# A change to a kernel

A Trainium2 kernel in Tile. Each change is traced through the code before it is run; then its result is given, and at the end why.

## The inputs

From the reference program:

~~~python
kernel_name = 'mk_xattn_ffn_d4_seqx_r4_9437e5'
~~~

The reference program's inputs, by name, type and shape:

~~~text
x: float32 [16, 256, 256]
ctx_1024: float32 [16, 256, 256]
mask_BxS2_ik0: int32 [16, 256]
L0_xattn_Wq: float32 [256, 256]
L0_xattn_Wk: float32 [256, 256]
L0_xattn_Wv: float32 [256, 256]
L0_ffn_Wg: float32 [8, 256]
L0_ffn_ln_scale: float32 [8, 256]
L0_ffn_ln_bias: float32 [8, 256]
L0_ffn_W1: float32 [8, 256, 64]
L0_ffn_b1: float32 [8, 64]
L0_ffn_W2: float32 [8, 64, 256]
L0_ffn_b2: float32 [8, 256]
L1_xattn_w_q: float32 [256, 256]
L1_xattn_w_kv: float32 [256, 512]
L1_xattn_w_proj: float32 [256, 256]
L1_xattn_b_proj: float32 [256]
L1_xattn_g_x: float32 [256]
L1_xattn_b_x: float32 [256]
L1_xattn_g_kv: float32 [256]
L1_xattn_b_kv: float32 [256]
L1_ffn_Wg: float32 [256, 16]
L1_ffn_W1: float32 [16, 256, 1024]
L1_ffn_A1: float32 [16, 256, 16]
L1_ffn_B1: float32 [16, 16, 1024]
L1_ffn_W2: float32 [16, 1024, 256]
L1_ffn_A2: float32 [16, 1024, 16]
L1_ffn_B2: float32 [16, 16, 256]
L2_xattn_Wq: float32 [256, 256]
L2_xattn_bq: float32 [256]
L2_xattn_Wk: float32 [256, 256]
L2_xattn_bk: float32 [256]
L2_xattn_Wv: float32 [256, 256]
L2_xattn_bv: float32 [256]
L2_xattn_Wo: float32 [256, 256]
L2_xattn_bo: float32 [256]
L2_ffn_ln1_w: float32 [256]
L2_ffn_c_attn_w: float32 [256, 768]
L2_ffn_c_proj_w: float32 [256, 256]
L2_ffn_ln2_w: float32 [256]
L2_ffn_router_w: float32 [256, 8]
L2_ffn_w1: float32 [256, 4096]
L2_ffn_w2: float32 [4096, 256]
L3_xattn_g1: float32 [256]
L3_xattn_b1: float32 [256]
L3_xattn_g2: float32 [256]
L3_xattn_b2: float32 [256]
L3_xattn_Wq: float32 [256, 512]
L3_xattn_Wkv: float32 [256, 1024]
L3_xattn_Wout: float32 [512, 256]
L3_xattn_bout: float32 [256]
L3_ffn_weight: float32 [256, 256]
L3_ffn_bias: float32 [256]
~~~

## The kernel

This version passes the check below. Parts that the changes do not touch are left out, as marked.

~~~python
from contextlib import ExitStack, contextmanager
import ml_dtypes
import numpy as np
import concourse.bass as bass
import concourse.tile as tile
from concourse import bass_isa, mybir
F32 = mybir.dt.float32
BF16 = mybir.dt.bfloat16
BF = ml_dtypes.bfloat16
I32 = mybir.dt.int32
U32 = mybir.dt.uint32
AF = mybir.ActivationFunctionType
# ... lines 13 to 16 left out
P = 128
B = 16
S = 256
D = 256
NI = S // P
NC = D // P
# ... lines 23 to 25 left out
MASK_FILL = -1e9
# ... lines 27 to 29 left out
def bcast(ap, axis, n):
    ap = ap.unsqueeze(axis)
    shape = list(ap.shape)
    shape[axis] = n
# ... lines 34 to 36 left out
class Stack:
    def __init__(self, ctx, tc, aps):
        self.ctx, self.tc, self.nc, self.a = ctx, tc, tc.nc, aps
        pool = lambda name, bufs, **kw: ctx.enter_context(tc.tile_pool(name=name, bufs=bufs, **kw))
        self.keep = pool("keep", 1)
        self.aw = pool("aw", 1)
        self.small = pool("small", 2)
        self.uid = 0
        self.dram = pool("dram", 1, space=bass.MemoryType.DRAM)
        self.x, self.ready, self.chores = [], None, []
        self.fetches, self.puts = [], []
        self.sides, self.ps_side = [], None
    def side(self, n=10**6, keep=0):
        for _ in range(min(n, len(self.sides) - keep)):
            self.sides.pop(0)()
    def side_sums(self):
        if self.ps_side is not None:
            return self.tile(self.ps_side, [P, 2, S], "side")
# ... lines 55 to 60 left out
    def psum(self, big, out, one):
        with ExitStack() as ctx:
            pool = lambda name, bufs: ctx.enter_context(
                self.tc.tile_pool(name=self.name(name), bufs=bufs, space=bass.MemoryType.PSUM)
# ... lines 65 to 67 left out
    def tile(self, pool, shape, tag, dtype=F32):
        return pool.tile(shape, dtype, tag=tag, name=self.name(tag))
    def constants(self):
# ... lines 71 to 85 left out
        self.vs = []
        for n in range(3):
            v = self.tile(self.keep, [P, NI, 16, 32], f"v{n}")
            nc.gpsimd.memset(v, 1.0)
            self.vs.append(v)
# ... lines 91 to 98 left out
    def loaded(self, key, shape, dtype=F32):
        t = self.tile(self.keep, shape, key, dtype)
        self.nc.scalar.dma_start(t, self.a[key])
        return t
    def load_rows(self, first, behind):
        nc = self.nc
        for b in range(first, behind):
            t = self.tile(self.keep, [P, NI, D], f"x{b}")
            nc.sync.dma_start(t, self.a["x"][b].rearrange("(i p) d -> p i d", p=P))
            self.x.append(t)
    def context(self, pool, b):
        t = self.tile(pool, [P, NI, D], "ctx")
        self.nc.sync.dma_start(t, self.a["ctx_1024"][b].rearrange("(i p) d -> p i d", p=P))
        return t
    def column(self, pool, key, n):
        t = self.tile(pool, [P, n], key)
        self.nc.sync.dma_start(t, self.a[key])
        return t
    def row(self, pool, key, n=D):
        t = self.tile(pool, [1, n], key)
        self.nc.sync.dma_start(t, self.a[key])
        return t
    def row_all(self, pool, key, n=D):
        t = self.tile(pool, [P, n], key)
        self.nc.sync.dma_start(t, self.a[key].partition_broadcast(P))
        return t
    def matrix(self, pool, src, tag, n):
        t = self.tile(pool, [P, src.shape[0] // P, n], tag)
        self.nc.sync.dma_start(t, src.rearrange("(c p) n -> p c n", p=P))
        return t
# ... lines 129 to 147 left out
    def centred(self, pool, src, mv, r, tag):
        t = self.tile(pool, [P, NI, D], tag)
# ... lines 150 to 156 left out
    def transposed(self, src, dst, scale=None, shift=None, ps=None):
        nc = self.nc
        if ps is None:
            ps = self.tile(self.ps_1, [P, NC, S], "ps1")
# ... lines 161 to 165 left out
        if scale is None:
            nc.scalar.copy(dst, ps)
            return
        for c in range(NC):
            nc.scalar.activation(
                dst[:, c, :], ps[:, c, :], AF.Identity,
                bias=0.0 if shift is None else shift[:, c : c + 1], scale=scale[:, c : c + 1],
            )
    PLANS = {
        "L0": (
            "pv3-1 r-2 turn_x+2 neg1+0",
            "q0+2 quotients1-1 r-2",
            "r-2 turn_c+2 pv0+0 load+4",
            "negT1+0 k0+2 q1+2",
            "pv1+0 r-2 x_stats+3",
            "turn_o-1 neg0+1 k1+2 v0+2 r-2",
            "pv2+0 x_norm+3 negT0+1",
            "quotients0+0 chores+0 v1+2 r-1",
        ),
        "L1": (
            "results+3 r-2 pv3-1",
            "results+3 quotients1-1 results+3 neg1+0 r-2 load+2 q0+2",
            "r-2 negT1+0",
            "q1+2 pv0+0",
            "x_stats+3 pv1+0 neg0+1",
            "turn_o-1 r-2 r-2 negT0+1",
            "pv2+0 p0-1 quotients0+0 x_norm+3",
            "p1-1 r-1 chores+0 turn_x+3",
        ),
        "L2": (
            "pv3-1 results+3 turn_x+2",
            "neg1+0 q+2 results+3 results+3",
            "negT1+0 x_stats+3 load+2 pv0+0",
            "quotients1-1",
            "pv1+0 x_norm+3 neg0+1",
# ... lines 201 to 204 left out
        "L2f": (
            "pv3-1 turn_x+2 r-2",
            "q0+2 r-2 quotients1-1 neg1+0 turn_c+2",
            "r-2 pv0+0",
            "negT1+0 k0+2 q1+2",
            "x_stats+3 pv1+0 k1+2 neg0+1 r-2",
            "turn_o-1 negT0+1 v0+2 r-2 quotients0+0",
            "inner-1 pv2+0 p0-1 x_norm+3",
            "p1-1 r-1 chores+0 v1+2",
        ),
    }
    def attention16(self, plan, *, after=None, **how):
        nc, tc = self.nc, self.tc
        self.how = how
        plan = [[(p[:-2], int(p[-2:])) for p in step.split()] for step in self.PLANS[plan]]
        with ExitStack() as ctx:
            pool = lambda name, bufs: ctx.enter_context(
                tc.tile_pool(name=self.name(name), bufs=bufs, reuse_waits="tile")
            )
            self.att1, self.att, self.att3 = pool("a1", 1), pool("a2", 2), pool("a3", 3)
            self.pTs, self.att6 = pool("a4", 4), pool("a6", 6)
            ctx.enter_context(self.psum(*how.get("banks", (2, 1, 3))))
            self.own, self.inner = how.get("own", False), how.get("inner", False)
            self.is_causal, self.masked = how.get("causal", False), how.get("masked", False)
# ... lines 229 to 234 stand in the diff
                if "rows" in how:
                    how["rows"]()
                self.ps_spare, self.v_free = (self.ps_big, "psb"), (2,)
                if self.ready:
# ... lines 239 to 259 stand in the diff
                                if jobs:
                                    if at(it + 1):
                                        self.in_step(at(it + 1), s)
                                    jobs.pop(0)()
                    for go in self.fetches:
                        go()
                    self.fetches = []
                while self.puts:
                    self.puts.pop(0)()
        self.ready = None
    def in_step(self, wm, s):
        t, e, jj = s // 4, s // 2 % 2, s % 2
        self.nc.gpsimd.tensor_copy(self.spot, wm["max"][0:1, t, 0, 2 * (1 - jj), e, 0:1])
    def do_load(self, w):
        b, dma = w["b"], self.nc.sync.dma_start
        if self.ahead:
            w["k"] = self.tile(self.att3, [P, 2, S], "k")
            dma(w["k"], self.ahead.k[b])
            w["v"] = self.vs[b % 3]
            dma(w["v"], self.ahead.v[b])
            if self.masked:
                w["fill"] = self.tile(self.att3, [P, 2, S], "fill", BF16)
                dma(w["fill"], self.ahead.fill[b])
        elif not self.own and b > 1:
            w["ctx"] = self.context(self.att, b)
    def do_r(self, w):
        if self.after is not None:
            if "after" not in w:
                w["after"] = self.after(w["b"], w.get("inner", self.x[w["b"]]))
# ... lines 289 to 292 left out
                w["results"] = self.ready.combine(w["b"])
            for _ in range(3):
                next(w["results"], None)
    def do_x_stats(self, w):
        w["mv"] = self.mean_var(self.att6, self.x[w["b"]], "x")
        w["xr"] = self.rstd(self.att, w["mv"], "x", self.how.get("q_twice", False))
        if self.inner:
            w["r"] = self.rstd(self.att6, w["mv"], "y")
    def do_x_norm(self, w):
        xs, o_add = self.x[w["b"]], self.how.get("o_add")
        w["xn"] = self.centred(self.att, xs, w["mv"], w["xr"], "xn")
        if o_add is not None:
            self.nc.gpsimd.tensor_tensor(xs, xs, bcast(o_add, 1, NI), ALU.add)
    def do_turn_x(self, w):
        w["xT"] = self.tile(self.att1, [P, NC, S], "xT")
        self.transposed(w["xn"], w["xT"], self.how.get("q_scale"), self.how.get("q_shift"))
    def do_turn_c(self, w):
        w["cT"] = w["xT"]
        if not self.own:
            w["cT"] = self.tile(self.att1, [P, NC, S], "cT")
            self.transposed(w["ctx"], w["cT"])
    def do_q(self, w, t=None):
        if t is None:
# ... lines 316 to 322 stand in the diff
            return
        q, qo = self.tile(self.att3, [P, 2, S], "q"), self.tile(self.att3, [P, 2, S], "qo")
        w["q"] = q, qo
        if "q_add" in how:
            nc.vector.tensor_tensor(q, ps, bcast(how["q_add"], 2, S), ALU.add)
            nc.scalar.activation(qo, q, AF.Copy, scale=self.odd)
        elif how.get("relu"):
            nc.vector.tensor_scalar(q, ps, 0.0, None, ALU.max)
            nc.vector.tensor_scalar(qo, ps, 0.0, self.odd, ALU.max, ALU.mult)
        else:
            nc.vector.tensor_copy(q, ps)
            nc.scalar.activation(qo, ps, AF.Copy, scale=self.odd)
    def do_k(self, w, t):
        nc, how = self.nc, self.how
        ps = self.half(w, "psk", how["wk"], w["cT"], t)
        if t == 0:
            return
        k = w["k"] = self.tile(self.att3, [P, 2, S], "k")
        if how.get("relu"):
            nc.scalar.activation(k, ps, AF.Relu)
        else:
            nc.scalar.copy(k, ps)
    def half(self, w, key, m, src, t):
        if t == 0:
            w[key] = self.tile(self.ps_1, [P, 2, S], "ps1")
        for c in range(NC):
            self.nc.tensor.matmul(
                w[key][:, t, :], m[:, c, t * P : (t + 1) * P], src[:, c, :], start=c == 0, stop=c == NC - 1
            )
        return w[key]
    def half_of_rows(self, w, key, src, m, i):
        if i == 0:
            w[key] = self.tile(self.ps_1, [P, NI, D], "ps1")
        for c in range(NC):
            self.nc.tensor.matmul(
                w[key][:, i, :], src[:, c, i * P : (i + 1) * P], m[:, c, :], start=c == 0, stop=c == NC - 1
            )
        return w[key]
    def do_v(self, w, i):
        nc, how = self.nc, self.how
# ... lines 363 to 369 stand in the diff
            nc.scalar.activation(into, part, AF.Relu)
        else:
            nc.scalar.copy(into, part)
    def scores(self, we, wm, s):
        nc, causal, masked, scale = self.nc, self.is_causal, self.masked, self.how["scale"]
        t, e, jj = s // 4, s // 2 % 2, s % 2
        rows = lambda j: slice(32 * j, 32 * j + (32 if e else 16))
        group = lambda j: slice(32 * j, 32 * j + 32)
        if we:
            pe = self.tile(self.ps_big, [P, 2, NI, S], "psb")
        if wm:
            pm = self.tile(self.ps_big, [P, 2, NI, S], "psb")
        for i in range(NI):
            at = slice(i * P, (i + 1) * P)
            for u in range(2):
                if we:
                    j = 2 * jj + u
                    q, k = we["q"][e], we["k"]
                    lo = i * P if causal else 0
                    nc.tensor.matmul(
                        pe[:, u, i, lo:S], k[rows(j), t, at], q[rows(j), t, lo:S], start=True, stop=False
                    )
                if wm:
# ... lines 393 to 395 left out
                    nc.tensor.matmul(
                        pm[:, u, i, 0:hi], q[rows(j), t, at], k[rows(j), t, 0:hi], start=True,
                        stop=not (causal or masked),
                    )
                if we:
                    j = 2 * jj + u
                    sel = self.sel[:, e, :] if not masked else we["fill"][:, e, at]
# ... lines 403 to 411 left out
            if wm and causal:
                for g in range(4):
                    for u in range(2):
                        rows_of = group(2 * (1 - jj) + u)
                        nc.tensor.matmul(
                            pm[:, u, i, at], self.parts[rows_of, g], self.causal[rows_of, g], start=False, stop=g == 3
                        )
        if we:
            pT = self.tile(self.pTs, [P, 2, NI, S], "pT")
            we["pT", s] = pT
            if not causal:
                nc.scalar.activation(pT, pe, AF.Exp, scale=scale)
            else:
                for i in range(NI):
                    nc.scalar.activation(
                        pT[:, :, i, i * P : S], pe[:, :, i, i * P : S], AF.Exp, scale=scale
# ... lines 428 to 451 left out
    def do_negT(self, w, t):
        nc = self.nc
        ps = self.tile(self.ps_1, [P, S], "ps1", BF16)
        for i in range(NI):
            nc.tensor.transpose(ps[:, i * P : (i + 1) * P], self.negs[t][:, i, :], self.ident_b)
        negT = self.tile(self.att3, [P, S], f"negT{t}", BF16)
        nc.scalar.copy(negT, ps)
        w.setdefault("negT", {})[t] = negT
    def do_pv(self, w, g):
# ... lines 461 to 473 left out
        if e == 1:
            uT = self.tile(self.att1, [P, 2, S], "uT")
            nc.scalar.copy(uT, po)
            w["uT", t] = uT
    def do_quotients(self, w, t):
        nc = self.nc
        if t == 0:
            w["o"] = self.tile(self.att1, [P, NI, D], "o")
        ps = self.tile(self.ps_1, [P, NI, 2, P], "ps1")
# ... lines 483 to 490 left out
    def do_turn_o(self, w):
        if "wo" not in self.how:
            self.nc.vector.tensor_tensor(self.x[w["b"]], self.x[w["b"]], w["o"], ALU.add)
            return
        w["oT"] = self.tile(self.att1, [P, NC, S], "oT")
        self.transposed(w["o"], w["oT"])
    def do_inner(self, w):
        if self.inner:
            w["inner"] = self.centred(self.att, self.x[w["b"]], w["mv"], w["r"], "inner")
    def do_p(self, w, i=None):
        if i is None:
            self.do_p(w, 0)
            return self.do_p(w, 1)
        if "wo" not in self.how:
            return
        ps = self.half_of_rows(w, "pso", w["oT"], self.how["wo"], i)
        if i == 1:
            rows = w.get("inner", self.x[w["b"]])
            self.nc.vector.tensor_tensor(rows, ps, rows, ALU.add)
    def weights16(self, name, out=True):
        keys = ("wq", "wk", "wv") + (("wo",) if out else ())
        return {k: self.matrix(self.aw, self.a[name + k], k, D) for k in keys}
# ... lines 513 to 522 left out
    def attention64(self, *, after, **how):
        nc, tc = self.nc, self.tc
        self.how, self.after = how, after
        plan = [[(p[:-2], int(p[-2:])) for p in step.split()] for step in self.PLAN64]
        with ExitStack() as ctx:
            pool = lambda name, bufs, **kw: ctx.enter_context(
                tc.tile_pool(name=self.name(name), bufs=bufs, reuse_waits="tile", **kw)
# ... lines 530 to 533 left out
            with tc.manual_schedule(engines=ALL):
                work = [{"b": b, "P": {}, "PT": {}, "oT": None} for b in range(B)]
                at = lambda b: work[b] if 0 <= b < B else None
# ... lines 537 to 557 left out
    def load64(self, w, t):
        ahead, dma = self.how["ahead"], self.nc.sync.dma_start
# ... lines 560 to 582 left out
        w["xT"] = self.tile(self.att1, [P, NC, S], "xT")
        self.transposed(w["xn"], w["xT"], self.how["q_scale"], self.how["q_shift"])
    def half64(self, m, src, t):
        ps = self.tile(self.ps_1, [P, 2, S], "ps1")
# ... lines 587 to 610 left out
        p, pm = self.tile(self.pTs, [P, 2, NI, S], "P"), w.pop(("pm", t))
# ... lines 612 to 638 left out
        po = self.tile(self.ps_1, [P, S], "ps1")
# ... lines 640 to 646 left out
    def p64(self, w, i):
        nc, xs, wo = self.nc, self.x[w["b"]][:, i, :], self.how["wo"]
        ps = self.tile(self.ps_1, [P, D], "ps1")
# ... lines 650 to 653 left out
        return {k: self.tile(pool, [P, 4 if k == "wo" else NC, D if k == "wo" else HN * HD], k) for k in ("wq", "wk", "wv", "wo")}
    def loads64(self, w, name):
        return [
            lambda k=k: self.nc.sync.dma_start(w[k], self.a[name + k].rearrange("(c p) n -> p c n", p=P)) for k in w
        ]
    def layer0(self):
        nc, tc, a = self.nc, self.tc, self.a
        with ExitStack() as ctx:
            own = ctx.enter_context(tc.tile_pool(name="l0", bufs=1))
            w = self.weights16("L0_", out=False)
            r = Routed(self, own, e=8, k=1, run=8, hidden=64, gate="L0_wg", tag="L0")
            t = {}
            def weights(one):
# ... lines 667 to 669 left out
                for key in ("ls", "lb"):
                    t[key] = self.tile(one, [P, NC, 8], key)
                    nc.sync.dma_start(t[key], a["L0_" + key].rearrange("(c p) e -> p c e", p=P))
# ... lines 673 to 676 left out
            def scaled(one):
                both = self.tile(one, [P, 8, NC * 64 + 1], "w1b")
                nc.vector.memset(both, 0.0)
                for c in range(NC):
                    nc.vector.tensor_tensor(
                        both[:, :, c * 64 : (c + 1) * 64], t["w1"][:, c], bcast(t["ls"][:, c], 2, 64), ALU.mult
                    )
                ps = self.tile(self.ps_1, [64, 8], "ps1")
# ... lines 685 to 690 left out
                nc.vector.tensor_tensor(both[0:64, :, NC * 64], ps, t["b1"], ALU.add)
                nc.sync.dma_start(r.w1.rearrange("(e p) n -> p e n", p=P), both)
            def after(b, rows):
                mv = self.mean_var(self.att, rows, "i")
                rs = self.rstd(self.att, mv, "i", True)
                yield
                xn = self.centred(self.att, rows, mv, rs, "rn")
                yield
                yield from r.route(self.att, b, xn)
            self.begin1()
            with tc.tile_pool(name="l0w", bufs=1) as one:
                load = lambda first: lambda: self.load_rows(first, min(first + 4, B))
                clear, *zeros = r.clear(one)
                self.chores += [load(4), r.constants, clear, r.begin, lambda: weights(one), load(8)]
                self.chores += [load(12), self.load1, *zeros]
# ... lines 706 to 708 left out
                self.attention16("L0", relu=True, scale=0.25, after=after, later=self.ahead1, rows=lambda: self.load_rows(1, 4), **w)
            self.next_weights = {k: self.matrix(self.aw, a["L1_" + k], k, D) for k in ("wq", "wo")}
            with self.low_rank1():
                r.experts(AF.Gelu, head=(14, 10), each=1, keep=10, sides=True)
    def begin1(self):
        self.held1 = ExitStack()
        self.right = lambda name, bufs, held=self.held1: held.enter_context(
            self.tc.tile_pool(name=name, bufs=bufs, side="right")
        )
        one, a = self.right("l1a", 1), self.a
        w = {k: self.tile(one, [P, NC, D], k) for k in ("wk", "wv")}
        scale, shift = self.tile(one, [P, 2], "gkv"), self.tile(one, [P, 2], "bkv")
        def load1():
            for k in ("wk", "wv"):
                self.nc.sync.dma_start(w[k], a["L1_" + k].rearrange("(c p) n -> p c n", p=P))
            self.nc.sync.dma_start(scale, a["L1_gkv"])
            self.nc.sync.dma_start(shift, a["L1_bkv"])
        self.load1 = load1
        self.ahead1 = Ahead(self, self.right, "L1", **w, norm=True, scale=scale, shift=shift, masked=True)
    @contextmanager
    def low_rank1(self):
        nc, a = self.nc, self.a
        own = self.right("l1", 1)
        r = self.routed1 = Routed(self, own, e=16, k=4, run=4, hidden=1024, gate="L1_wg", tag="L1")
        with ExitStack() as held:
            lora = self.right("lora", 3, held)
            def load(e):
                def go():
                    nc.sync.dma_start(r.w2[:, e], a["L1_w2"][e].rearrange("(f p) d -> p f d", p=P))
                return go
            def low_rank(e, half):
                at = slice(half * 512, half * 512 + 512)
                t = {}
                def read():
# ... lines 743 to 745 left out
                    nc.sync.dma_start(t["w1"], a["L1_w1"][e, :, at].rearrange("(c p) f -> p c f", p=P))
# ... lines 747 to 771 left out
            pieces, self.sides = self.sides, []
            pieces.insert(6, r.begin)
            sums = [low_rank(e, half) for e in range(4) for half in range(2)]
            self.sides += [sums[0][0], sums[1][0]]
            for n, (_, first, second) in enumerate(sums):
                if n % 2 == 0:
                    self.sides.append(load(n // 2))
                self.sides += [*pieces[:2], *(read for read, *_ in sums[n + 2 : n + 3]), first, second]
                del pieces[:2]
            self.sides += pieces
            yield
    def layer1(self):
        r, w = self.routed1, self.next_weights
        with self.held1:
            self.held2 = ExitStack()
            pool = lambda name, bufs: self.held2.enter_context(self.tc.tile_pool(name=name, bufs=bufs))
            one = pool("l2x", 1)
            kv = {k: self.matrix(self.aw, self.a["L2_" + k], k, D) for k in ("wk", "wv")}
            self.ahead2 = Ahead(
                self, pool, "L2", **kv, k_add=self.column(one, "L2_bk", 2), v_add=self.row_all(one, "L2_bv")
            )
            with self.tc.tile_pool(name="l1x", bufs=1) as own:
                col = lambda key: self.column(own, key, 2)
                def after(b, rows):
                    mv = self.mean_var(self.att, rows, "i")
                    rs = self.rstd(self.att, mv, "i")
                    yield
                    xn = self.centred(self.att, rows, mv, rs, "rn")
                    yield
                    yield from r.route(self.att, b, xn)
                self.attention16(
                    "L1", scale=0.25, q_twice=True, q_scale=col("L1_gx"), q_shift=col("L1_bx"), masked=True,
                    o_add=self.row_all(own, "L1_bo"), after=after, ahead=self.ahead1, later=self.ahead2, **w,
# ... lines 805 to 823 stand in the diff
            )
            def load(e):
                def go():
                    at = slice(e * 512, e * 512 + 512)
                    nc.sync.dma_start(r.w2[:, e], a["L2f_w2"][at, :].rearrange("(f p) d -> p f d", p=P))
                return go
            self.chores += [r.constants, *(load(e) for e in range(3)), r.begin, *(load(e) for e in range(3, 8)), *loads]
            def after(b, rows):
                mv = self.mean_var(self.att, rows, "i")
                rs = self.rstd(self.att, mv, "i")
                yield
                xn = self.centred(self.att, rows, mv, rs, "rn")
# ... lines 836 to 852 stand in the diff
        with self.held3, self.tc.tile_pool(name="l3", bufs=1) as own:
            col = lambda key: self.column(own, key, 2)
            def after(b, rows):
                mv = self.mean_var(self.att, rows, "i")
                rs = self.rstd(self.att, mv, "i")
                yield
                xn = self.centred(self.att, rows, mv, rs, "rn")
                yield
                xnT = self.xnT[:, b]
                self.transposed(xn, xnT)
                yield
                nc.vector.tensor_reduce(
                    self.x_maxes[:, b : b + 1], xnT, AX.XY, ALU.max, apply_absolute_value=True
                )
                yield
            self.attention64(
                after=after, scale=0.125, q_scale=col("L3_g1"), q_shift=col("L3_b1"),
                o_add=self.row_all(own, "L3_bo"), ahead=self.ahead3, **w,
            )
    def fp8_scale(self, pool, sums, amax, tag):
        nc = self.nc
        row = self.tile(sums, [P, 2, S], "ps1")[0:1, 0, 0:P]
        nc.tensor.transpose(row, amax, self.ident)
# ... lines 876 to 882 left out
    def fp8_rounded(self, pool, src, s, s20, dst, n):
        nc = self.nc
        t, big = self.tile(pool, [P, NC, n], "t8"), self.tile(pool, [P, NC, n], "big8")
        nc.scalar.activation(big, src, AF.Copy, scale=s20)
        nc.scalar.activation(t, src, AF.Copy, scale=s)
# ... lines 888 to 892 left out
    def layer3(self, out, w):
        nc, tc = self.nc, self.tc
        with ExitStack() as ctx:
            pool = lambda name, bufs: ctx.enter_context(tc.tile_pool(name=name, bufs=bufs, reuse_waits="tile"))
            one = pool("q1", 1)
            self.xnT, self.x_maxes = self.tile(one, [P, B, NC, S], "xnT"), self.tile(one, [P, B], "x_maxes")
            wt, bias = self.tile(one, [P, NC, D], "w"), self.tile(one, [3, D], "bias")
# ... lines 900 to 902 left out
            wq = self.tile(one, [P, NC, D], "wq8", BF16)
            def scaled(sums, values, tag):
                n = values.shape[-1]
                ps = self.tile(sums, [P, 2, S], "ps1")[:, 0, 0:n]
                nc.tensor.matmul(ps, self.ones, values, start=True, stop=True)
                all_ = self.tile(one, [P, n], tag + "all")
# ... lines 909 to 911 left out
            def load():
                nc.sync.dma_start(wt, self.a["L3_w"].rearrange("(c p) n -> p c n", p=P))
            def rounded():
                w_max = self.tile(one, [P, 1], "w_max")
                nc.vector.tensor_reduce(w_max, wt, AX.XY, ALU.max, apply_absolute_value=True)
                s, inv = self.fp8_scale(one, self.ps_1, w_max, "w")
                both = self.tile(one, [1, 2], "wboth")
                nc.vector.tensor_copy(both[:, 0:1], s)
                nc.vector.tensor_scalar(both[:, 1:2], s, 2.0 ** 20, None, ALU.mult)
                both = scaled(self.ps_1, both, "w")
                self.fp8_rounded(one, wt, both[:, 0:1], both[:, 1:2], wq, D)
                scales.append((both, inv))
            self.chores += [load, lambda: None, rounded]
            self.layer3_attention(w)
            two = pool("q2", 2)
            space = dict(space=bass.MemoryType.PSUM)
            sums, ps_1 = (ctx.enter_context(tc.tile_pool(name=n, bufs=b, **space)) for n, b in (("pss", 2), ("psq", 4)))
            with tc.manual_schedule(engines=ALL):
# ... lines 930 to 939 left out
                bias3 = self.tile(one, [3, D], "bias3", BF16)
                for n in range(3):
                    part = self.tile(one, [3, D], f"part{n}", BF16)
# ... lines 943 to 945 left out
                    at = self.ident[0:3, n : n + 1]
                    if n == 0:
                        nc.vector.tensor_scalar(bias3, part, at, None, ALU.mult)
                    else:
                        nc.vector.scalar_tensor_tensor(bias3, part, at, bias3, ALU.mult, ALU.add)
                def first(b):
                    xq = self.tile(two, [P, NC, S], "xq8", BF16)
                    self.fp8_rounded(two, self.xnT[:, b], three[:, 0:1], three[:, 1:2], xq, S)
                    return xq
                xq = first(0)
                for b in range(B):
                    ps = self.tile(ps_1, [P, NI, D], "psq")
                    for i in range(NI):
                        nc.tensor.matmul(ps[:, i, :], ones3, bias3, start=True, stop=False)
                        for c in range(NC):
                            nc.tensor.matmul(
                                ps[:, i, :], xq[:, c, i * P : (i + 1) * P], wq[:, c, :], start=False, stop=c == NC - 1
                            )
                    if b + 1 < B:
                        xq = first(b + 1)
                    o = self.tile(two, [P, NI, D], "o16", BF16)
                    nc.scalar.activation(o, ps, AF.Copy, scale=three[:, 2:3])
                    nc.vector.tensor_tensor(self.x[b], self.x[b], o, ALU.add)
                    nc.sync.dma_start(out[b].rearrange("(i p) d -> p i d", p=P), self.x[b])
    def run(self, out):
        self.load_rows(0, 1)
        self.constants()
        self.sent = self.tile(self.dram, [8 * Routed.region, D], "sent")
# ... lines 974 to 984 stand in the diff
        self.one, self.two, self.four = (pool(what, n) for what, n in (("ahead1", 1), ("ahead2", 2), ("ahead4", 4 if norm else 3)))
        self.lead = 4 if norm else 3
        self.wk, self.wv = wk, wv
        self.norm, self.scale, self.shift, self.k_add, self.v_add, self.masked = norm, scale, shift, k_add, v_add, masked
        self.nk = wk.shape[-1] // P
        dram = lambda shape, what, dtype=F32: [s.tile(s.dram, shape, f"{name}{what}{b}", dtype) for b in range(B)]
        self.k = dram([P, self.nk, S], "k")
        self.v = dram([P, NI, 16, 32] if self.nk == 2 else [P, NI, HN * HD], "v")
        if masked:
            self.fill = dram([P, 2, S], "fill", BF16)
    def pieces(self):
        work, calls = [{"b": b} for b in range(B)], []
        def go(*jobs):
            jobs = [(f, work[b], *more) for f, b, *more in jobs if 0 <= b < B]
            if jobs:
                calls.append(lambda: [f(w, *more) for f, w, *more in jobs])
        for b in range(-4, B):
            go((self.load, b + self.lead), (self.turn, b + 1))
            for h in range(self.nk // 2):
                go(*([(self.stats, b + 3)] if h == 0 else []), (self.keys, b, h))
            if self.nk == 2:
                go((self.norms, b + 2), (self.values, b))
            else:
                for i in range(NI):
                    go(*([(self.norms, b + 2)] if i == 0 else []), (self.values64, b, i))
        return calls
    def load(self, w):
        s = self.s
        w["ctx"] = s.context(self.four, w["b"])
        if self.masked:
            w["raw"] = self.mask(w["b"])
    def stats(self, w):
        if self.norm:
            w["mv"] = self.s.mean_var(self.four, w["ctx"], "c")
            w["r"] = self.s.rstd(self.four, w["mv"], "c")
    def norms(self, w):
        if self.norm:
# ... lines 1022 to 1034 left out
    def fills(self):
        s, raws, calls = self.s, {}, []
        for b in range(B):
            def load(b=b):
                raws[b] = self.mask(b)
# ... lines 1040 to 1046 left out
            calls += [load, make]
        return [calls[0], *(lambda c=calls[n : n + 2]: [f() for f in reversed(c)] for n in range(1, 2 * B - 1, 2)), calls[-1]]
    def turn(self, w):
        w["cT"] = self.s.tile(self.two, [P, NC, S], "cT")
        self.s.transposed(w["ctx"], w["cT"], self.scale, self.shift, self.s.side_sums())
    def keys(self, w, h):
        s, nc = self.s, self.s.nc
        if h == 0:
            w["k"] = s.tile(self.two, [P, self.nk, S], "k")
        k = w["k"][:, 2 * h : 2 * h + 2, :]
        ps = s.side_sums()
        for t in range(2):
            for c in range(NC):
                nc.tensor.matmul(
                    ps[:, t, :], self.wk[:, c, (2 * h + t) * P : (2 * h + t + 1) * P], w["cT"][:, c, :],
# ... lines 1062 to 1065 left out
        elif self.k_add is not None:
# ... lines 1067 to 1072 left out
    def values(self, w):
        s, nc = self.s, self.s.nc
        ps = s.side_sums()
        for i in range(NI):
            for c in range(NC):
                nc.tensor.matmul(
                    ps[:, i, :], w["cT"][:, c, i * P : (i + 1) * P], self.wv[:, c, :], start=c == 0, stop=c == NC - 1
                )
        v = s.vs[s.v_free[w["b"] % len(s.v_free)]]
        heads = lambda t: t.rearrange("p i (h d) -> p i h d", h=16)
        into, part = v[:, :, :, 0:16], heads(ps)
        if self.v_add is not None:
# ... lines 1085 to 1087 left out
        (nc.scalar if self.v_add is None else nc.sync).dma_start(self.v[w["b"]], v)
    def values64(self, w, i):
        s, nc = self.s, self.s.nc
        v = w["v"] = w.get("v", s.vs[s.v_free[w["b"] % len(s.v_free)]].rearrange("p i h d -> p i (h d)"))
        ps = s.side_sums().rearrange("p u n -> p (u n)")
        for c in range(NC):
            nc.tensor.matmul(ps, w["cT"][:, c, i * P : (i + 1) * P], self.wv[:, c, :], start=c == 0, stop=c == NC - 1)
# ... lines 1095 to 1097 left out
class Routed:
    rows = B * S
    region = rows + P
    most = 132
    def __init__(self, stack, pool, *, e, k, run, hidden, gate, tag, scale=None, w1=None):
        self.s, self.nc = stack, stack.nc
        self.e, self.k, self.run, self.hidden, self.scale = e, k, run, hidden, scale
        s, nc = stack, self.nc
        self.by_choice = run == e
        self.slots = k if self.by_choice else run
        self.asked = 2 if self.by_choice else 1
        self.tiles = self.rows * k * run // e // P + (run - 1 if self.by_choice else 0)
        self.all_tiles = self.tiles if self.by_choice else self.rows * min(k, run) // P + run - 1
        tile = lambda shape, name, dtype=F32: s.tile(pool, shape, name, dtype)
        keep = lambda shape, name, dtype=F32: s.tile(s.keep, shape, name + tag, dtype)
        self.small = hidden == 64
        self.nf = max(hidden // P, 1)
        self.groups, self.wide = max(hidden // 512, 1), min(hidden, 512)
        cols = NC * self.wide + self.small
        self.w1 = s.tile(s.dram, [run * self.groups * P, cols], "rw1" + tag) if w1 is None else w1
        if self.small:
            self.w2 = tile([hidden + 1, run, D], "rw2")
        else:
            self.w2 = tile([P, run, self.nf, D], "rw2")
        self.wg = tile([P, NC, e], "rwg")
        self.c, self.todo = {}, [(self.wg, s.a[gate].rearrange("(c p) e -> p c e", p=P))]
        def load(key, shape, dtype=F32, part=None):
            t = self.c[key] = tile(shape, key, dtype)
            src = s.a[f"{key}_{tag}"] if f"{key}_{tag}" in s.a else s.a[key]
            self.todo.append((t, src if part is None else src[:, 0:part]))
        load("c_below", [P, run, run])
        load("c_upto", [P, run, run])
        load("c_before", [P, P], BF16)
        load("c_ones_b", [P, P], BF16)
        load("c_jk", [P, 2])
        load("c_p", [P, 1])
        load("c_base", [P, run], part=run)
        self.next = tile([P, run], "next")
        n = self.rows // P
        self.pos = tile([P, n, self.slots], "pos")
        self.chosen = tile([P, n, self.slots, run if self.by_choice else 1], "chosen")
        self.gates = keep([P, n, self.slots], "gates")
        self.index = keep([P, n, self.slots], "index", I32)
        self.sent = s.sent
        self.results = s.results[0 : self.all_tiles * P, :]
        self.group, self.scatters = "scatters" + tag, []
        self.bound = run * self.region - 1
# ... lines 1145 to 1160 left out
        s, nc, e, k, run, slots, c = self.s, self.nc, self.e, self.k, self.run, self.slots, self.c
        tile = lambda shape, tag, dtype=F32: s.tile(pool, shape, tag, dtype)
        tt, ts, reduce = nc.vector.tensor_tensor, nc.vector.tensor_scalar, nc.vector.tensor_reduce
        xT = s.tile(s.att1, [P, NC, S], "rT")
        s.transposed(xn, xT, self.scale)
        yield
        lg = s.tile(s.ps_1, [P, NI, e], "ps1")
# ... lines 1168 to 1176 left out
        some = lg[:, :, 0:run]
# ... lines 1178 to 1197 left out
        ps = s.tile(s.ps_1, [P, 3, run], "ps1")
# ... lines 1199 to 1271 left out
        expert, before, most = tile("expert"), tile("before"), tile("most")
# ... lines 1273 to 1287 left out
    def indices(self, pool, rows, n, end):
# ... lines 1289 to 1291 left out
        shift, edge, more = tile([P, run], "shift"), tile([P, run], "edge"), tile([P, run], "more")
# ... lines 1293 to 1303 left out
        nr, slots = self.rows // P, self.slots
        if self.by_choice:
# ... lines 1306 to 1311 left out
            shift = of(shift, "of_shift")
# ... lines 1313 to 1315 left out
            more = of(more, "of_more")
            yield
            index = self.index.rearrange("p n k -> p (n k)")
        else:
            pos, index = self.pos, self.index
            shift, edge, more = bcast(shift, 1, nr), bcast(edge, 1, nr), bcast(more, 1, nr)
        at = tile(list(pos.shape), "at")
# ... lines 1323 to 1329 left out
    def experts(self, func, head=(0, 0), each=0, keep=0, sides=False):
# ... lines 1331 to 1340 left out
        with ExitStack() as ctx:
            pool = lambda name, bufs, **kw: ctx.enter_context(tc.tile_pool(name=s.name(name), bufs=bufs, **kw))
            one, two, four, eight = pool("r1", 1), pool("r2", 2), pool("r4", 4), pool("r8", 8)
            space = dict(space=bass.MemoryType.PSUM)
            w1s = pool("rw", 8 if self.small else 3 * self.groups)
            ps, ps1 = pool("rps", 2, **space), pool("rps1", 1 if sides else 2, **space)
# ... lines 1347 to 1351 left out
            done = s.tile(one, [P, run], "done")
            nc.vector.tensor_scalar(done, end, self.c["c_p"], None, ALU.is_le)
            first, expert = self.table(one, "p", done, [P, 1], self.c["c_p"], n, last, step)
            both = s.tile(one, [P, 3], "both")
# ... lines 1356 to 1371 left out
            def registers(t):
                if t % 8 == 0:
                    at = slice(t, min(t + 8, P))
# ... lines 1375 to 1388 left out
            def load(start):
                x = s.tile(eight, [P, D], "ex")
                go = nc.sync.dma_start(x, self.sent[bass.ds(start, P), :]).ins
                for put in self.scatters:
                    tc.add_manual_dep(go, put.name, DATA, reason="rows of any scatter")
                return x
# ... lines 1395 to 1410 left out
            def hiddens(t, ws, xT):
# ... lines 1412 to 1421 left out
                for g, w in enumerate(ws):
                    ph = s.tile(ps, [P, 4, P], "psh")
                    for f in range(4):
                        for c in range(NC):
                            at = c * self.wide + f * P
# ... lines 1427 to 1443 left out
            early, many = 6, self.tiles
# ... lines 1445 to 1479 left out
            more = nc.values_load(total, max_val=self.all_tiles, **limits)
            with tc.If(more > many):
# ... lines 1482 to 1484 left out
                done = s.tile(one, [1, left, run], "rdone")
# ... lines 1486 to 1491 left out
                with tc.For_i(0, left, 1) as t:
                    start = nc.values_load(late[:, 0, bass.ds(t, 1)], engines=[eng.SP], max_val=far, **limits)
                    place = nc.values_load(late[:, 1, bass.ds(t, 1)], engines=[eng.PE], max_val=most, **limits)
                    at = nc.values_load(late[:, 2, bass.ds(t, 1)], engines=[eng.SP], max_val=w1_most, **limits)
# ... lines 1496 to 1531 left out
def laid_out(i):
# ... lines 1533 to 1542 left out
    fill, col = 4.0 * MASK_FILL, np.zeros(P, np.float32)
# ... lines 1544 to 1548 left out
    above = np.arange(P)[None, :] > np.arange(P)[:, None]
# ... lines 1550 to 1573 left out
    for h in range(2):
        for n in range(2):
            at = slice(512 * h + 256 * n, 512 * h + 256 * n + 256)
# ... lines 1577 to 1612 left out
~~~

## The check

Each version is built for the chip and then run in the instruction-level simulator with its race detector on. The run must end, and the outputs must be finite and agree with the reference within bounds. A version can fail by a data race, a semaphore race, a deadlock, NaN or inf, wrong values, a read of memory that it has not written, or a refusal by the build. The simulator fills memory that was never written with NaN and refuses most reads of bytes that still belong to an earlier tile. Tile gives a tile its slot at its first write; tiles of one tag take their slots in the order in which the code first writes them, while other ready work may be reordered; a deadlock over slots is found when the kernel is built.

## Change 1, to the kernel above

~~~diff
--- before.py
+++ after.py
@@ -229,6 +229,10 @@
             self.after, self.ahead, later = after, how.get("ahead"), how.get("later")
             with tc.manual_schedule(engines=ALL):
                 work = [{"b": b} for b in range(B)]
+                early = how.get("early")
+                if early is not None:
+                    early.rest()
+                    work[: len(early.work)] = early.work
                 if not (self.own or self.ahead):
                     for b in range(2):
                         work[b]["ctx"] = self.context(self.att, b)
@@ -239,21 +243,21 @@
                     self.ready.standing(self.att1)
                 at = lambda b: work[b] if 0 <= b < B else None
                 lags = [lag for step in plan for _, lag in step]
-                for it in range(-max(lags), B - min(lags)):
+                for it in range(-1 if early else -max(lags), B - min(lags)):
                     if self.ready and self.ready.asked <= it + 4 < B:
                         self.fetches += self.ready.fetched(it + 4)
                     for s in range(8):
                         self.scores(at(it), at(it + 1), s)
                         self.side(1 if it < 0 else 10**6 if it < B - 1 else 0)
                         if later is not None and (it, s) == (B - 1, 1):
-                            self.sides, self.v_free = later.pieces(), (1, 2)
+                            self.sides, self.v_free = later.pieces(), (0, 2) if "v_first" in how else (1, 2)
                         if it >= B - 1 and self.sides:
                             self.side(1)
                         for piece, lag in plan[s]:
                             if piece == "chores":
                                 for _ in range(min(3, len(self.chores)) if it >= 0 else 0):
                                     self.chores.pop(0)()
-                            elif at(it + lag):
+                            elif at(it + lag) and piece not in at(it + lag).get("done", ()):
                                 getattr(self, "do_" + piece.rstrip("0123"))(at(it + lag), *map(int, piece[len(piece.rstrip("0123")):]))
                         if at(it + 1) or at(it - 2):
                             for jobs in [self.fetches or self.puts] + ([self.puts] if s in (1, 3) else []):
@@ -316,7 +320,7 @@
             self.do_q(w, 0)
             return self.do_q(w, 1)
         nc, how = self.nc, self.how
-        if t == 0:
+        if t == 0 and "done" not in w:
             w["max"] = self.tile(self.att, [P, 2, NI, 4, 2, 3], "max")
         ps = self.half(w, "psq", how["wq"], w["xT"], t)
         if t == 0:
@@ -363,7 +367,7 @@
         ps = self.half_of_rows(w, "psv", w["cT"], how["wv"], i)
         if i == 0:
             return
-        v = w["v"] = self.vs[w["b"] % 3]
+        v = w["v"] = self.vs[(w["b"] + how.get("v_first", 0)) % 3]
         heads = lambda t: t.rearrange("p i (h d) -> p i h d", h=16)
         into, part = v[:, :, :, 0:16], heads(ps)
         if how.get("relu"):
@@ -805,19 +809,35 @@
                 )
             w = self.next_weights = {k: self.matrix(self.aw, self.a["L2_" + k], k, D) for k in ("wq", "wo")}
             r.experts(AF.Gelu_apprx_tanh, head=(8, 4), sides=True)
-    def layer2_attention(self):
+    def begin3(self, w3):
+        self.held3 = ExitStack()
+        pool = lambda name, bufs: self.held3.enter_context(self.tc.tile_pool(name=name, bufs=bufs, side="right"))
+        one = pool("l3x", 1)
+        col = lambda key: self.column(one, key, 2)
+        self.ahead3 = Ahead(
+            self, pool, "L3", wk=w3["wk"], wv=w3["wv"], norm=True, scale=col("L3_g2"), shift=col("L3_b2"),
+        )
+    def early_ffn(self, held):
+        pool = lambda name, bufs: held.enter_context(self.tc.tile_pool(name=name, bufs=bufs, side="right"))
+        ln1 = self.tile(pool("early", 1), [P, 2], "L2f_ln1")
+        def load():
+            self.nc.sync.dma_start(ln1, self.a["L2f_ln1"])
+            return {k: self.matrix(self.aw, self.a["L2f_" + k], k, D) for k in ("wq", "wk", "wv")}
+        return Early(self, pool, load, dict(q_twice=True, q_scale=ln1, v_first=1))
+    def layer2_attention(self, early):
         w = self.next_weights
         with self.held2, self.tc.tile_pool(name="l2a", bufs=1) as own:
             self.attention16(
                 "L2", scale=0.25, q_add=self.column(own, "L2_bq", 2), o_add=self.row_all(own, "L2_bo"),
-                ahead=self.ahead2, banks=(3, 1, 1), **w,
+                ahead=self.ahead2, later=early, banks=(3, 1, 1), **w,
             )
-    def layer2_ffn(self, loads, w3):
+    def layer2_ffn(self, loads, early, held):
         nc, tc, a = self.nc, self.tc, self.a
         with ExitStack() as ctx:
             own = ctx.enter_context(tc.tile_pool(name="l2", bufs=1))
-            w = self.weights16("L2f_")
-            ln1 = self.column(own, "L2f_ln1", 2)
+            w = {k: early.how[k] for k in ("wq", "wk", "wv")}
+            w["wo"] = self.matrix(self.aw, a["L2f_wo"], "wo", D)
+            ln1 = early.how["q_scale"]
             r = Routed(
                 self, own, e=8, k=2, run=8, hidden=512, gate="L2f_wg", tag="L2", scale=self.column(own, "L2f_ln2", 2),
                 w1=a["L2f_w1"],
@@ -836,17 +856,11 @@
                 nc.gpsimd.tensor_tensor(self.x[b], self.x[b], rows, ALU.add)
                 yield
                 yield from r.route(self.att, b, xn)
-            self.held3 = ExitStack()
-            pool = lambda name, bufs: self.held3.enter_context(self.tc.tile_pool(name=name, bufs=bufs, side="right"))
-            one = pool("l3x", 1)
-            col = lambda key: self.column(one, key, 2)
-            self.ahead3 = Ahead(
-                self, pool, "L3", wk=w3["wk"], wv=w3["wv"], norm=True, scale=col("L3_g2"), shift=col("L3_b2"),
-            )
             self.attention16(
                 "L2f", own=True, causal=True, scale=0.25, q_twice=True, q_scale=ln1, inner=True, after=after,
-                later=self.ahead3, **w
+                later=self.ahead3, early=early, v_first=1, **w
             )
+            held.close()
             r.experts(AF.Gelu, head=(12, 7), each=1, keep=24, sides=True)
     def layer3_attention(self, w):
         nc, a = self.nc, self.a
@@ -974,11 +988,50 @@
         self.results = self.tile(self.dram, [Routed.most * P, D], "results")
         self.layer0()
         self.layer1()
-        self.layer2_attention()
-        with self.tc.tile_pool(name="l3w", bufs=1) as pool:
+        with self.tc.tile_pool(name="l3w", bufs=1, side="right") as pool:
             w = self.weights64(pool)
-            self.layer2_ffn(self.loads64(w, "L3_"), w)
+            self.begin3(w)
+            with ExitStack() as held:
+                early = self.early_ffn(held)
+                self.layer2_attention(early)
+                self.layer2_ffn(self.loads64(w, "L3_"), early, held)
             self.layer3(out, w)
+class Early:
+    done = ("x_stats", "x_norm", "turn_x", "turn_c", "q0", "q1", "k0", "k1", "v0", "v1", "load")
+    def __init__(self, stack, pool, load, how):
+        self.s, self.load, self.how = stack, load, dict(how)
+        self.two = pool("early2", 2)
+        self.work = [{"b": b, "done": self.done} for b in range(2)]
+    def tile(self, shape, dtype, tag, name):
+        s = self.s
+        if tag == "ps1":
+            return s.tile(s.ps_big, [P, 2, NI, S], "psb")[:, 0]
+        return self.att.tile(shape, dtype, tag=tag, name=name)
+    def within(self, jobs):
+        s = self.s
+        kept = {k: getattr(s, k) for k in ("how", "own", "inner", "att", "att1", "att3", "att6", "ps_1")}
+        self.att = s.att
+        s.how, s.own, s.inner = self.how, True, True
+        s.att3 = s.att6 = self.two
+        s.att = s.ps_1 = self
+        for f, *more in jobs:
+            f(*more)
+        for k, v in kept.items():
+            setattr(s, k, v)
+    def pieces(self):
+        s = self.s
+        self.how.update(self.load())
+        calls = []
+        for w in self.work:
+            both = lambda f, w=w: [(f, w, 0), (f, w, 1)]
+            calls += [[(s.do_x_stats, w)], [(s.do_x_norm, w)], [(s.do_turn_x, w), (s.do_turn_c, w)], both(s.do_q), both(s.do_k)]
+            calls += [both(s.do_v)]
+        return [lambda jobs=jobs: self.within(jobs) for jobs in calls]
+    def rest(self):
+        s = self.s
+        s.side()
+        for w in self.work:
+            w["max"] = s.tile(s.att, [P, 2, NI, 4, 2, 3], "max")
 class Ahead:
     def __init__(self, stack, pool, name, *, wk, wv, norm=False, scale=None, shift=None, k_add=None, v_add=None, masked=False):
         s = self.s = stack
~~~

### Trace

1. The hunks, in order.
- `attention16` head: takes `how["early"]`, calls `early.rest()`, and replaces `work[0]` and `work[1]`.
- Loop: starts at -1 when `early` is given. `v_free` becomes `(0, 2)` under `v_first`. Pieces named in `done` are skipped.
- `do_q`: the `max` tile is not made for early work.
- `do_v`: index into `self.vs` shifts by `v_first`.
- `begin3` and `early_ffn` are new: right-side pools `l3x`, Ahead's pools, `early` and `early2`.
- `layer2_attention` gets `later=early`. `layer2_ffn` takes wq, wk, wv and ln1 from `early.how`, loads only wo, and closes `held` before the experts.
- `run`: `l3w` moves to the right side and opens before L2 attention.
- Class `Early`: substitutes pools and turns tag `ps1` into half of a `psb` tile.

2. Do all early pieces run? `pieces()` is called at (it, s) = (15, 1). Two works of six calls give 12. `if it >= B - 1 and self.sides: self.side(1)` pops one per step: 7 in it=15 (s=1..7). With `pv3-1` in L2, min lag is at most -1, so it=16 exists and takes the other 5. If any were left, `rest()` calls `s.side()` after the new pools exist. All 12 are done before L2f.

3. Is x[0] or x[1] final when read? L2's additions to x[0] (results+3, o_add in `do_x_norm`, `do_p`) belong to b=0 and 1, issued many iterations before it=15. `within` sets `s.how = self.how`, which has no `o_add`, so `do_x_norm` does not add it again. Tile tracks the read after the write on x. Closed.

4. V buffers. L2 uses `vs[b % 3]`: b=15 is vs[0], b=14 vs[2], b=13 vs[1]. Early puts b=0 into vs[1] and b=1 into vs[2]. The last reader of vs[2] is `pv3-1` at it=15, s=0, written before the sides are installed. The pv pieces of b=15 read vs[0] only. The DMA that filled each vs tile brought the columns 16:32 from a stored vs tile that had the ones, and `do_v` writes only 0:16.
In L2f, b=2 goes to vs[0] (it=0, s=7) and b=3 to vs[1] at it=1, s=7, after `pv3-1` of b=0 at it=1, s=0. b=15 goes to (15+1)%3 = 1, and `v_free` is (0, 2); b=14 in vs[0] is read last at it=15, s=0, before (15,1). Consistent.

5. Weights. `self.how.update(self.load())` writes tags wq, wk, wv in `aw`, one slot each. The old wq is read last by `q+2` at it=13. The old wk and wv belong to `ahead2`, whose pieces filled the DRAM k and v that L2 loads, so their readers precede this point too. No slot waits for a later reader, so no cycle. The wo tag is replaced only in `layer2_ffn`, after L2's last `do_p`. Is ln1 written before its first read? `load` issues its DMA at `pieces()`, and the first reader is `do_turn_x` two calls later. Closed.

6. Are the substituted pools usable? `Stack.tile` calls `pool.tile(shape, dtype, tag=tag, name=...)`, matching `Early.tile(self, shape, dtype, tag, name)`. For `ps1` it gives `[P, 2, NI, S]` sliced `[:, 0]`, which is [128, 2, 256]: 2048 bytes, exactly one bank. Every early request is [P, NC, S], [P, 2, S] or [P, NI, D], all that shape. In `half` the t=0 group closes before t=1 starts, so the second `start` clears bits of a finished sum only, which the Trainium skill's PSUM page allows.
Rotation: banks=(3,1,1) gives `psb` three slots of two banks. Each early call writes one such tile per job pair and evacuates it before the next call, while `scores` in it=15 allocates only `pe`, with `at(16)` None. No held tile blocks a later one.

7. SBUF slots of early tiles. `two` has 2 slots; q, qo, k, mv and r are each made once per work, two in all. They stay live to `scores`, and mv and r to `inner-1`, with no third tile. `xT` is in L2's `att1`, one slot: `turn_x+2` last ran at it=13, and w0's q, k and v are read before w1's `do_turn_x`. `cT` is `xT` because `s.own` is True. `xn` and `xr` go to L2's `att` and die before that pool closes. `att1` is saved but not replaced, harmlessly.

8. `max`. Early's `do_q` skips it, and `rest()` makes both in the L2f `att` pool. Is the third tile too soon? b=2's is requested at it=0, s=1, before `neg1+0` of b=0 in that step, but a slot is given at the first write, in `scores` of it=1. By then b=0's neg pieces are done. First writes go b=0 (it=-1), b=1 (it=0), b=2 (it=1). Closed.

9. Loop start at -1. Max lag is 3, so the first trip reaches b=2 for x_stats and x_norm, which are not done yet. Lag +2 pieces reach b=1, skipped by `done`. At it=0, `turn_x+2`, q, k and v handle b=2. `neg0+1` at it=-1 serves b=0 as before. Chores start at it >= 0, unchanged in number. The names `q0`, `k1`, `v0` match the plan strings. `inner`, `p0`, `r`, `pv` are not in `done` and still run for b=0 and 1.

10. Pool nesting. Right side: held1 closes with `layer1`, then l3w, l3x with the Ahead pools, early, early2. `held.close()` removes early2 and early, the top. `held3` closes inside `layer3_attention`, then l3w last. Left: held2 closes around L2. The stack order holds on both sides. A second close by `with ExitStack()` finds nothing.

11. Space. L2 attention now also holds l3w (16 KiB if HN*HD is 512, as `wo`'s four row blocks suggest), Ahead's L3 pools and early2 (q, qo, k: 12 KiB). L2f gains about 12 KiB. Many tile shapes (combine, route, constants) are left out, so the total cannot be formed. This remains a real but unproved risk of a refusal.

12. Races across the two schedules: early q, k, v and r are written under L2's schedule and read under L2f's through the same tile objects, in pools still open. Tile sets those waits. The partly seen `mean_var` and `rstd` only request tiles by tag as far as the calls show.

13. Weighing. No ordering, slot or index fault was found. The riskiest new access is `do_v` of early b=1 into vs[2], closed by `pv3-1` at it=15, s=0 standing before `later.pieces()`. The unformed space total is the main doubt. A pass is expected.

Verdict before the run: it passes the check (chance of passing: 73 in 100).

### Result

The version passed the check.

## Why change 1 passed

A near version deadlocked:

~~~text
DeadlockException: Deadlock detected!
Tile wo_4494_21216 (needed by I-21217, InstDMACopy from kernel.py::127) is waiting for a slot of tag 'wo' of pool 'aw' (bufs=1); all of that tag's slots are held by wo_3142_14247.
Tile xT_4476_21138 (needed by I-21144, InstActivation from kernel.py::170) is waiting for a slot of tag 'xT' of pool 'a1_3576' (bufs=1); all of that tag's slots are held by xT_4441_21004.
If the tiles on a line above must be live at the same time, raise bufs= for their tag or give some of them another tag.
  line 1665, in kernel: with tile.TileContext(nc) as tc, ExitStack() as ctx:
~~~

From that version to this one:

~~~diff
--- before.py
+++ after.py
@@ -251,5 +251,5 @@
                         self.side(1 if it < 0 else 10**6 if it < B - 1 else 0)
                         if later is not None and (it, s) == (B - 1, 1):
-                            self.sides, self.v_free = later.pieces(), (1, 2)
+                            self.sides, self.v_free = later.pieces(), (0, 2) if "v_first" in how else (1, 2)
                         if it >= B - 1 and self.sides:
                             self.side(1)
@@ -368,5 +368,5 @@
         if i == 0:
             return
-        v = w["v"] = self.vs[w["b"] % 3]
+        v = w["v"] = self.vs[(w["b"] + how.get("v_first", 0)) % 3]
         heads = lambda t: t.rearrange("p i (h d) -> p i h d", h=16)
         into, part = v[:, :, :, 0:16], heads(ps)
@@ -824,5 +824,5 @@
             self.nc.sync.dma_start(ln1, self.a["L2f_ln1"])
             return {k: self.matrix(self.aw, self.a["L2f_" + k], k, D) for k in ("wq", "wk", "wv")}
-        return Early(self, pool, load, dict(q_twice=True, q_scale=ln1))
+        return Early(self, pool, load, dict(q_twice=True, q_scale=ln1, v_first=1))
     def layer2_attention(self, early):
         w = self.next_weights
@@ -859,5 +859,5 @@
             self.attention16(
                 "L2f", own=True, causal=True, scale=0.25, q_twice=True, q_scale=ln1, inner=True, after=after,
-                later=self.ahead3, early=early, **w
+                later=self.ahead3, early=early, v_first=1, **w
             )
             held.close()
@@ -1026,6 +1026,5 @@
             both = lambda f, w=w: [(f, w, 0), (f, w, 1)]
             calls += [[(s.do_x_stats, w)], [(s.do_x_norm, w)], [(s.do_turn_x, w), (s.do_turn_c, w)], both(s.do_q), both(s.do_k)]
-            if w["b"] == 1:
-                calls += [both(s.do_v)]
+            calls += [both(s.do_v)]
         return [lambda jobs=jobs: self.within(jobs) for jobs in calls]
     def rest(self):
@@ -1034,6 +1033,4 @@
         for w in self.work:
             w["max"] = s.tile(s.att, [P, 2, NI, 4, 2, 3], "max")
-        for i in range(NI):
-            s.do_v(self.work[0], i)
 class Ahead:
     def __init__(self, stack, pool, name, *, wk, wv, norm=False, scale=None, shift=None, k_add=None, v_add=None, masked=False):
~~~

The tight place is `xT` in L2's `att1`, which has one slot. `within` replaces `att`, `att3`, `att6` and `ps_1` but not `att1`, and own attention sets `w["cT"] = w["xT"]`. So the b=0 tile must lose its last reader, `do_v`, before b=1's `do_turn_x` writes. `calls += [both(s.do_v)]` now puts that reader first.

The near version took `do_v` only for b=1 and left b=0 to `s.do_v(self.work[0], i)` in `rest()`. The message fits: xT_4476_21138, needed by InstActivation I-21144, waits for xT_4441_21004. These are likely b=1's and b=0's tiles. The release needed matmuls written later, in `rest()`, after L2's PSUM pools had closed. The wo_4494_21216 line is likely a consequence: wo_3142_14247 is probably L2's `wo`, whose last `do_p` stood behind the stall.

The early `do_v` needs a free V buffer. Under `b % 3`, b=0 would take vs[0], which L2's b=15 still reads. `v_first=1` sends b=0 to vs[1] and b=1 to vs[2]. Their last L2 readers are b=13 and b=14, done by (15, 0), before the pieces are made at (15, 1). L2f's b=15 then uses vs[1], so `(0, 2)` is free.

The rule, from the message and the code: a one-slot tag is given on only after its holder's last reader.

The trace in hindsight. Steps 7 and 4 decided it: step 7 put w0's q, k and v before w1's `do_turn_x`, and step 4 showed vs[1] and vs[2] free and `(0, 2)` right. Step 13 ranked only vs[2] as riskiest, while the near run broke on `xT`, which step 7 had closed.

Step 8 rested on left-out lines for the first write of `max`, and step 12 on the unseen `mean_var` and `rstd`. Step 11 could not form the space total; the pass settles that the build found room. It also settles the pool nesting of step 10 and the slot rotation of steps 6 to 8 in the build and simulator. The chip was not run.

To carry over. When work is moved ahead of a pool or phase change, check that the last reader of each one-slot tile precedes the next writer of that tag (moving with the work if need be), and that the buffer this reader's piece writes is free by then.
